# The rank-16 down-projection matmuls that fill the z columns of the shared PSUM bank

A Trainium2 kernel in raw Bass, reviewed for correctness before it was run.

## The reference

~~~python
import numpy as np
import jax
import jax.numpy as jnp
def _softmax(x, axis=-1):
    return jax.nn.softmax(x, axis=axis)
def _gelu(x):
    return jax.nn.gelu(x, approximate=True)
def _silu(x):
    return jax.nn.silu(x)
def _sigmoid(x):
    return jax.nn.sigmoid(x)
def _layernorm(x, axis=-1, eps=1e-05):
    m = jnp.mean(x, axis=axis, keepdims=True)
    v = jnp.var(x, axis=axis, keepdims=True)
    return (x - m) / jnp.sqrt(v + eps)
def _scatter_add(tgt, idx, src, axis=0):
    return tgt.at[idx].add(src)
def _segment_sum(src, seg, n):
    return jax.ops.segment_sum(src, seg, n)
kernel_name = 'mk_cond_resid_d2_seqx_r2_7e80f1'
def setup_inputs(seed: int=0):
    np.random.seed(seed)
    _w = jnp.asarray
    def _rec_inputs():
        import jax
        import jax.numpy as jnp
        _rk = jax.random.key(seed)
        x = -7.109e-05 + 0.9999 * jax.random.normal(jax.random.fold_in(_rk, 1), (64, 128, 2048), jnp.float32)
        _lenS = 128 - jax.random.randint(jax.random.fold_in(_rk, 7), (64,), 0, max(1, 128 // 4) + 1, jnp.int32)
        _lenS2 = 128 - jax.random.randint(jax.random.fold_in(_rk, 8), (64,), 0, max(1, 128 // 4) + 1, jnp.int32)
        itok_B_0_15 = jax.random.randint(jax.random.fold_in(_rk, 11), (64,), 0, 16, jnp.int32)
        itok_B_4_50 = jax.random.randint(jax.random.fold_in(_rk, 12), (64,), 4, 51, jnp.int32)
        return (x, itok_B_0_15, itok_B_4_50)
    x, itok_B_0_15, itok_B_4_50 = _rec_inputs()
    def _L0_cond_setup():
        import jax, jax.numpy as jnp
        import numpy as np
        NUM_CONDITIONS = 16
        IN_CH = 128
        OUT_CH = 128
        B = 64
        T = 2048
        key = jax.random.key(seed)
        k_x, k_w, k_c = jax.random.split(key, 3)
        x = jax.random.normal(k_x, (B, IN_CH, T), dtype=jnp.float32)
        bound = float(np.sqrt(6.0 / IN_CH))
        weights = jax.random.uniform(k_w, (NUM_CONDITIONS, IN_CH, OUT_CH), dtype=jnp.float32, minval=-bound, maxval=bound)
        condition = jax.random.randint(k_c, (B,), 0, NUM_CONDITIONS, dtype=jnp.int64)
        return {'x': x, 'weights': weights, 'condition': condition}
    _L0_cond_all = _L0_cond_setup()
    _L0_cond_in = {k: v for k, v in _L0_cond_all.items() if k in ('weights',)}
    del _L0_cond_all
    def _L1_cond_setup():
        import jax, jax.numpy as jnp
        import numpy as np
        RANK = 16
        ALPHA = 16.0
        SCALING = ALPHA / RANK
        key = jax.random.key(seed)
        k1, k2, k3, k4 = jax.random.split(key, 4)
        batch, n_tok, d_in, d_out, n_adapters, rank = (8, 1024, 2048, 2048, 64, RANK)
        x = jax.random.normal(k1, (batch, n_tok, d_in), dtype=jnp.float32)
        A = jax.random.normal(k2, (n_adapters, d_out, rank), dtype=jnp.float32) * 0.02
        B = jax.random.normal(k3, (n_adapters, rank, d_in), dtype=jnp.float32)
        adapter_ids = jax.random.randint(k4, (batch,), 0, n_adapters, dtype=jnp.int32)
        return {'x': x, 'A': A, 'B': B, 'adapter_ids': adapter_ids}
    _L1_cond_all = _L1_cond_setup()
    _L1_cond_in = {k: v for k, v in _L1_cond_all.items() if k in ('A', 'B')}
    del _L1_cond_all
    return {'x': x, 'itok_B_0_15': itok_B_0_15, 'itok_B_4_50': itok_B_4_50, 'L0_cond_weights': _L0_cond_in['weights'], 'L1_cond_A': _L1_cond_in['A'], 'L1_cond_B': _L1_cond_in['B']}
def reference(x, itok_B_0_15, itok_B_4_50, L0_cond_weights, L1_cond_A, L1_cond_B):
    import jax
    import jax.numpy as jnp
    def _L0_cond_ref(x, weights, condition):
        import jax, jax.numpy as jnp
        import numpy as np
        NUM_CONDITIONS = 16
        IN_CH = 128
        OUT_CH = 128
        B = 64
        T = 2048
        W = weights[condition]
        return jnp.einsum('bct,bcd->bdt', x, W)
    def _L1_cond_ref(x, A, B, adapter_ids):
        import jax, jax.numpy as jnp
        import numpy as np
        RANK = 16
        ALPHA = 16.0
        SCALING = ALPHA / RANK
        B_req = B[adapter_ids]
        A_req = A[adapter_ids]
        Bx = jnp.einsum('bni,bri->bnr', x, B_req)
        out = jnp.einsum('bnr,bor->bno', Bx, A_req)
        return out * SCALING
    x = x + _L0_cond_ref(x, L0_cond_weights, itok_B_0_15)
    x = x + _L1_cond_ref(x, L1_cond_A, L1_cond_B, itok_B_4_50)
    return x
_drawn_inputs = setup_inputs
def setup_inputs(seed=0):
    import zlib
    import numpy as np
    out = dict(_drawn_inputs(seed))
    spreads = {}
    factors = {}
    for name, (base, spread) in spreads.items():
        noise = np.random.default_rng([zlib.crc32(name.encode()), seed]).standard_normal(out[name].shape)
        drawn = base * np.exp(spread * noise) if base else spread * noise
        out[name] = jnp.asarray(drawn.astype(out[name].dtype))
    for name, factor in factors.items():
        out[name] = (out[name] * factor).astype(out[name].dtype)
    return out
~~~

## The kernel before

This version passed the check below.

~~~python
from contextlib import ExitStack
import concourse.bass as bass
from concourse import mybir
F32 = mybir.dt.float32
F32R = mybir.dt.float32r
I32 = mybir.dt.int32
ALU = mybir.AluOpType
AX = mybir.AxisListType
P = 128
BATCHES, CHANNELS, TIME = 64, 128, 2048
CONDITIONS = 16
RANK = 16
HL = 2 * RANK
TILE = 32
CHUNKS = TIME // P
UNITS = 4
IN_UNIT = CHUNKS // UNITS
UNIT = IN_UNIT * P
BLOCK = 32
QUADS = P // BLOCK
JS = UNIT // BLOCK
LEAVES = (3, 0, 1, 2)
BY_ACT, BY_DVE = LEAVES[0::2], LEAVES[1::2]
BODY = 4
TURNS = BATCHES // BODY
def live(count):
    return not (isinstance(count, int) and count <= 0)
def exists(b, last):
    return not (last and b >= BODY)
def cond_lora_residual(nc, x, cond_ids, adapter_ids, weights, lora, out):
    with ExitStack() as ctx:
        def sbuf(name, shape, dtype=F32):
            return ctx.enter_context(nc.sbuf_tensor(name, shape, dtype))
        def psum(name):
            return ctx.enter_context(nc.psum_tensor(name, [P, UNIT], F32))
        def sem(name):
            return ctx.enter_context(nc.semaphore(name))
        ident = sbuf("ident", [P, P])
        spread = sbuf("spread", [P, P // RANK, RANK])
        w_all = sbuf("w_all", [P, CONDITIONS, P])
        ids = sbuf("ids", [1, 2, BATCHES], I32)
        w_first = [sbuf(f"w_first{k}", [P, P]) for k in range(2)]
        x_in = [sbuf(f"x_in{k}", [P, TIME]) for k in range(BODY)]
        x_out = [sbuf(f"x_out{k}", [P, TIME]) for k in range(BODY)]
        m_sel = [sbuf(f"m_sel{k}", [P, P]) for k in range(BODY)]
        ab_in = [sbuf(f"ab_in{k}", [P, (CHUNKS + JS) * RANK]) for k in range(BODY)]
        a_hl = [sbuf(f"a_hl{i}", [P, JS, HL], F32R) for i in range(2)]
        at_turn = sbuf("at_turn", [P, JS, BLOCK])
        at = [sbuf(f"at{i}", [P, JS, BLOCK], F32R) for i in range(2)]
        ft = [[sbuf(f"ft{i}{u}", [P, UNIT]) for u in range(UNITS)] for i in range(2)]
        z_t = sbuf("z_t", [P, P])
        g_hi = sbuf("g_hi", [P, P], F32R)
        g_lo = sbuf("g_lo", [P, P], F32R)
        f_last = psum("f_last")
        f_bank = [[psum(f"f_bank{i}{u}") for u in range(UNITS - 1)] + [f_last] for i in range(2)]
        zg_bank = psum("zg_bank")
        z_ps = zg_bank[:, 0:P]
        g_ps = zg_bank[:, P:2 * P]
        ids_in = sem("ids_in")
        w_in = sem("w_in")
        w_first_in = [sem(f"w_first_in{k}") for k in range(2)]
        first_loaded = [sem(f"first_loaded{u}") for u in range(UNITS)]
        x_loaded = [sem(f"x_loaded{k}") for k in range(BODY)]
        ab_loaded = [sem(f"ab_loaded{k}") for k in range(BODY)]
        stored = [sem(f"stored{k}") for k in range(BODY)]
        ident_zeroed = sem("ident_zeroed")
        ident_made = sem("ident_made")
        constants_made = sem("constants_made")
        m_picked = sem("m_picked")
        a_rounded = sem("a_rounded")
        a_split = sem("a_split")
        a_turned = sem("a_turned")
        at_made = sem("at_made")
        f_made = sem("f_made")
        copied = sem("copied")
        z_done = sem("z_done")
        z_joined = sem("z_joined")
        g_done = sem("g_done")
        g_rounded = sem("g_rounded")
        g_split = sem("g_split")
        low_done = sem("low_done")
        act_evacuated = sem("act_evacuated")
        dve_evacuated = sem("dve_evacuated")
        def raw_a(k):
            return ab_in[k][:, CHUNKS * RANK:].rearrange("p (j r) -> p j r", r=RANK)
        block = ctx.enter_context(nc.Block())
        @block.sync
        def _(sp):
            def adapter_of(b):
                return sp.value_load(ids[0:1, 1, bass.ds(b, 1)], min_val=0, max_val=lora.shape[0] - 1)
            def load_x(k, b):
                sp.dma_start(x_in[k][:], x[b]).then_inc(x_loaded[k], 16)
            def load_ab(k, adapter):
                sp.dma_start(ab_in[k][:], lora[adapter]).then_inc(ab_loaded[k], 16)
            sp.dma_start(ids[0:1, 0, :], cond_ids).then_inc(ids_in, 16)
            sp.dma_start(ids[0:1, 1, :], adapter_ids).then_inc(ids_in, 16)
            for u in range(UNITS):
                cols = slice(UNIT * u, UNIT * (u + 1))
                sp.dma_start(x_in[0][:, cols], x[0, :, cols]).then_inc(first_loaded[u], 16)
            sp.wait_ge(ids_in, 32)
            for k in range(2):
                cond = sp.value_load(ids[0:1, 0, k:k + 1], min_val=0, max_val=CONDITIONS - 1)
                sp.dma_start(w_first[k][:], weights[cond]).then_inc(w_first_in[k], 16)
                load_ab(k, adapter_of(k))
                if k == 0:
                    load_x(1, 1)
            sp.dma_start(w_all[:], weights.rearrange("m c d -> c m d")).then_inc(w_in, 16)
            for k in range(2, BODY):
                load_x(k, k)
                load_ab(k, adapter_of(k))
            def turn(q, last):
                for k in range(BODY):
                    b = BODY * q + k
                    if not last:
                        sp.wait_ge(f_made, UNITS * (b + 1))
                        load_x(k, b + BODY)
                        adapter = adapter_of(b + BODY)
                        sp.wait_ge(z_done, b + 1)
                        sp.wait_ge(a_split, b + 1)
                        load_ab(k, adapter)
                    if not (last and k >= BODY - 2):
                        sp.wait_ge(act_evacuated, len(BY_ACT) * (b + 1))
                        sp.wait_ge(dve_evacuated, len(BY_DVE) * (b + 1))
                        sp.dma_start(out[b], x_out[k][:]).then_inc(stored[k], 16)
            turn(0, False)
            with sp.Fori(1, TURNS - 1) as q:
                turn(q, False)
            turn(TURNS - 1, True)
            for b in (BATCHES - 2, BATCHES - 1):
                for i, u in enumerate(LEAVES):
                    cols = slice(UNIT * u, UNIT * (u + 1))
                    if u in BY_ACT:
                        sp.wait_ge(act_evacuated, len(BY_ACT) * b + i // 2 + 1)
                    else:
                        sp.wait_ge(dve_evacuated, len(BY_DVE) * b + i // 2 + 1)
                    sp.dma_start(out[b, :, cols], x_out[b % BODY][:, cols]).then_inc(stored[b % BODY], 16)
            for k in range(BODY):
                sp.wait_ge(stored[k], 16 * (TURNS if k < BODY - 2 else TURNS - 1 + UNITS))
        @block.gpsimd
        def _(pool):
            nc.gpsimd.memset(ident[:], 0.0).then_inc(ident_zeroed, 1)
            pool.wait_ge(ident_zeroed, 1)
            nc.gpsimd.affine_select(out=ident[:], in_=ident[:], compare_op=ALU.not_equal, fill=1.0, base=0,
                                    pattern=[[-1, P]], channel_multiplier=1).then_inc(ident_made, 1)
            def pick_m(k, b):
                cond = pool.value_load(ids[0:1, 0, bass.ds(b, 1)], min_val=0, max_val=CONDITIONS - 1)
                nc.gpsimd.tensor_tensor(m_sel[k][:], w_all[:, cond, :], ident[:], ALU.add).then_inc(m_picked, 1)
            def round_a(k):
                nc.gpsimd.tensor_copy(a_hl[k % 2][:, :, 0:RANK], raw_a(k)).then_inc(a_rounded, 1)
            def rest_of_a(k, b):
                pool.wait_ge(a_rounded, b + 1)
                nc.gpsimd.tensor_tensor(a_hl[k % 2][:, :, RANK:HL], raw_a(k), a_hl[k % 2][:, :, 0:RANK],
                                        ALU.subtract).then_inc(a_split, 1)
            def place_at(k):
                nc.gpsimd.tensor_copy(at[k % 2][:], at_turn[:]).then_inc(at_made, 1)
            pool.wait_ge(ids_in, 32)
            pool.wait_ge(ident_made, 1)
            for k in range(2):
                pool.wait_ge(w_first_in[k], 16)
                nc.gpsimd.tensor_tensor(m_sel[k][:], w_first[k][:], ident[:], ALU.add).then_inc(m_picked, 1)
            for k in range(2):
                pool.wait_ge(ab_loaded[k], 16)
                round_a(k)
                rest_of_a(k, k)
            pool.wait_ge(a_turned, 1)
            place_at(0)
            pool.wait_ge(w_in, 16)
            pick_m(2, 2)
            def turn(q, last):
                for k in range(BODY):
                    b = BODY * q + k
                    if exists(k + 3, last):
                        if live(UNITS * b):
                            pool.wait_ge(f_made, UNITS * b)
                        if exists(k + 2, last):
                            pool.wait_ge(a_turned, b + 1)
                            pool.wait_ge(ab_loaded[(k + 2) % BODY], 16 * (q + (k + 2) // BODY + 1))
                        pick_m((k + 3) % BODY, b + 3)
                    if exists(k + 2, last):
                        if not exists(k + 3, last):
                            pool.wait_ge(a_turned, b + 1)
                            pool.wait_ge(ab_loaded[(k + 2) % BODY], 16 * TURNS)
                        round_a((k + 2) % BODY)
                        pool.wait_ge(a_turned, b + 2)
                        if live(b):
                            pool.wait_ge(low_done, b)
                        rest_of_a((k + 2) % BODY, b + 2)
                        place_at(k + 1)
                if last:
                    pool.wait_ge(a_turned, BATCHES)
                    pool.wait_ge(low_done, BATCHES - 2)
                    place_at(BODY - 1)
            turn(0, False)
            with pool.Fori(1, TURNS - 1) as q:
                turn(q, False)
            turn(TURNS - 1, True)
        @block.scalar
        def _(act):
            def copy_unit(k, u, b):
                act.wait_ge(f_made, UNITS * b + u + 1)
                nc.scalar.copy(ft[k % 2][u][:], f_bank[k % 2][u][:]).then_inc(copied, 1)
            def evacuate(k, u):
                nc.scalar.copy(x_out[k][:, UNIT * u:UNIT * (u + 1)], f_bank[k % 2][u][:]).then_inc(act_evacuated, 1)
            for u in range(UNITS):
                copy_unit(0, u, 0)
            for u in range(UNITS - 1):
                copy_unit(1, u, 1)
            def turn(q, last):
                for k in range(BODY):
                    b = BODY * q + k
                    if live(q):
                        act.wait_ge(stored[k], 16 * q)
                    act.wait_ge(low_done, b + 1)
                    for u in BY_ACT:
                        evacuate(k, u)
                    if exists(k + 1, last):
                        copy_unit(k + 1, UNITS - 1, b + 1)
                    if exists(k + 2, last):
                        for u in range(UNITS - 1):
                            copy_unit(k + 2, u, b + 2)
            turn(0, False)
            with act.Fori(1, TURNS - 1) as q:
                turn(q, False)
            turn(TURNS - 1, True)
        @block.vector
        def _(dve):
            def evacuate(k, u):
                nc.vector.tensor_copy(x_out[k][:, UNIT * u:UNIT * (u + 1)], f_bank[k % 2][u][:]).then_inc(dve_evacuated, 1)
            def turn_a(k, b):
                dve.wait_ge(a_split, b + 1)
                if live(b):
                    dve.wait_ge(at_made, b)
                nc.vector.transpose(at_turn[:], a_hl[k % 2][:].bitcast(F32)).then_inc(a_turned, 1)
            def join_z(b):
                dve.wait_ge(z_done, b + 1)
                nc.vector.tensor_copy(z_t[:], z_ps).then_inc(z_joined, 1)
            def split_g(b):
                dve.wait_ge(g_done, b + 1)
                nc.vector.tensor_copy(g_hi[:], g_ps).then_inc(g_rounded, 1)
                dve.wait_ge(g_rounded, b + 1)
                nc.vector.tensor_tensor(g_lo[:], g_ps, g_hi[:], ALU.subtract).then_inc(g_split, 1)
            dve.wait_ge(ident_made, 1)
            first_halves = ident[:].rearrange("k (m t r) -> k t r m", t=TILE // RANK, r=RANK)[:, 0:1]
            nc.vector.tensor_reduce(spread[:], first_halves.to_broadcast([P, P // RANK, RANK, P // TILE]),
                                    AX.X, ALU.add).then_inc(constants_made, 1)
            turn_a(0, 0)
            join_z(0)
            split_g(0)
            def turn(q, last):
                for k in range(BODY):
                    b = BODY * q + k
                    if live(q):
                        dve.wait_ge(stored[k], 16 * q)
                    dve.wait_ge(low_done, b + 1)
                    for u in BY_DVE:
                        evacuate(k, u)
                    if exists(k + 1, last):
                        turn_a(k + 1, b + 1)
                        join_z(b + 1)
                        split_g(b + 1)
            turn(0, False)
            with dve.Fori(1, TURNS - 1) as q:
                turn(q, False)
            turn(TURNS - 1, True)
        @block.tensor
        def _(pe):
            def mix_unit(k, u, b, turns):
                k = k % BODY
                if isinstance(b, int) and b == 0:
                    pe.wait_ge(first_loaded[u], 16)
                elif u == 0:
                    pe.wait_ge(x_loaded[k], 16 * (turns - (k == 0)))
                if u == 0:
                    pe.wait_ge(m_picked, b + 1)
                before = b - 1 if u == UNITS - 1 else b - 2
                if live(before + 1):
                    if u in BY_ACT:
                        pe.wait_ge(act_evacuated, len(BY_ACT) * before + BY_ACT.index(u) + 1)
                    else:
                        pe.wait_ge(dve_evacuated, len(BY_DVE) * before + BY_DVE.index(u) + 1)
                for c in range(IN_UNIT):
                    last = nc.tensor.matmul(f_bank[k % 2][u][:, P * c:P * (c + 1)],
                                            x_in[k][:, UNIT * u + P * c:UNIT * u + P * (c + 1)], m_sel[k][:],
                                            start=(c == 0), stop=(c == IN_UNIT - 1), skip_group_check=True)
                last.then_inc(f_made, 1)
            def sum_z(k, units, b, turns):
                if units[0] == 0:
                    pe.wait_ge(ab_loaded[k % BODY], 16 * turns)
                for u in units:
                    pe.wait_ge(copied, UNITS * b + u + 1)
                    for c in range(IN_UNIT):
                        first = RANK * (IN_UNIT * u + c)
                        last = nc.tensor.matmul(z_ps[TILE * c:TILE * (c + 1), :],
                                                ab_in[k % BODY][:, first:first + TILE],
                                                ft[k % 2][u][:, P * c:P * (c + 1)],
                                                start=(u == 0), stop=(u == UNITS - 1))
                if units[-1] == UNITS - 1:
                    last.then_inc(z_done, 1)
            def spread_z(b):
                pe.wait_ge(z_joined, b + 1)
                nc.tensor.matmul(g_ps, spread[:].rearrange("k n r -> k (n r)"), z_t[:],
                                 start=True, stop=True).then_inc(g_done, 1)
            def add_low_rank(k, b):
                pe.wait_ge(at_made, b + 1)
                for made, part in ((g_rounded, g_hi), (g_split, g_lo)):
                    pe.wait_ge(made, b + 1)
                    for c in range(IN_UNIT):
                        for u in range(UNITS):
                            rows = slice(BLOCK * u, BLOCK * (u + 1))
                            js = slice(c * (P // BLOCK), (c + 1) * (P // BLOCK))
                            last = nc.tensor.matmul(f_bank[k % 2][u][:, P * c:P * (c + 1)],
                                                    at[k % 2][rows, js, :].rearrange("m j i -> m (j i)"), part[rows, :],
                                                    start=False, stop=(part is g_lo and c == IN_UNIT - 1),
                                                    skip_group_check=True)
                last.then_inc(low_done, 1)
            pe.wait_ge(ident_made, 1)
            pe.wait_ge(constants_made, 1)
            for u in range(UNITS):
                mix_unit(0, u, 0, 1)
            mix_unit(1, 0, 1, 1)
            sum_z(0, (0, 1, 2, 3), 0, 1)
            mix_unit(1, 1, 1, 1)
            spread_z(0)
            mix_unit(1, 2, 1, 1)
            def turn(q, last):
                for k in range(BODY):
                    b = BODY * q + k
                    add_low_rank(k, b)
                    if exists(k + 1, last):
                        sum_z(k + 1, (0, 1, 2), b + 1, q + (k + 1) // BODY + 1)
                        mix_unit(k + 1, 3, b + 1, q + (k + 1) // BODY + 1)
                    if exists(k + 2, last):
                        mix_unit(k + 2, 0, b + 2, q + (k + 2) // BODY + 1)
                    if exists(k + 1, last):
                        sum_z(k + 1, (3,), b + 1, q + (k + 1) // BODY + 1)
                    if exists(k + 2, last):
                        mix_unit(k + 2, 1, b + 2, q + (k + 2) // BODY + 1)
                    if exists(k + 1, last):
                        spread_z(b + 1)
                    if exists(k + 2, last):
                        mix_unit(k + 2, 2, b + 2, q + (k + 2) // BODY + 1)
            turn(0, False)
            with pe.Fori(1, TURNS - 1) as q:
                turn(q, False)
            turn(TURNS - 1, True)
_INS = ['x', 'itok_B_0_15', 'itok_B_4_50', 'L0_cond_weights']
def laid_out_b(b):
    n = b.shape[0]
    return b.reshape(n, RANK, CHUNKS, P).transpose(0, 3, 2, 1).reshape(n, P, CHUNKS * RANK)
def laid_out_a(a):
    n = a.shape[0]
    return a.reshape(n, UNITS, JS, BLOCK, RANK).transpose(0, 1, 3, 2, 4).reshape(n, P, JS * RANK)
def kernel(**inputs):
    import numpy as np
    import concourse.bacc as bacc
    from concourse.bass_utils import run_bass_kernel_spmd
    nc = bacc.Bacc("TRN2", target_bir_lowering=False, num_devices=1)
    given = {name: np.asarray(inputs[name]) for name in _INS}
    given["lora"] = np.concatenate([laid_out_b(np.asarray(inputs["L1_cond_B"])),
                                    laid_out_a(np.asarray(inputs["L1_cond_A"]))], axis=2)
    arrays, args = {}, []
    for name, a in given.items():
        if name.startswith("itok"):
            a = a.reshape(1, -1)
        a = np.ascontiguousarray(a)
        arrays[f"in_{name}"] = a
        args.append(nc.dram_tensor(f"in_{name}", a.shape, mybir.dt.from_np(a.dtype), kind="ExternalInput").ap())
    out = nc.dram_tensor("out", (BATCHES, P, TIME), F32, kind="ExternalOutput").ap()
    cond_lora_residual(nc, *args, out)
    result = run_bass_kernel_spmd(nc, [arrays], core_ids=[0])
    turned = result.results[0]["out"].reshape(BATCHES, P, CHUNKS, CHANNELS)
    return np.ascontiguousarray(turned.transpose(0, 3, 2, 1)).reshape(BATCHES, CHANNELS, TIME)
~~~

## The change

Each of the four chunk matmuls in `sum_z` multiplies a block of the adapter's B by the evacuated activations and places its partial z in its own 32-partition quadrant. Only 16 of those 32 rows carry the rank, so the change narrows the stationary operand to `RANK` columns and the output to `RANK` partitions. The matmuls then stop computing the second half of each quadrant, which holds the neighbouring chunk's B columns and which the `spread` matrix weights with zero.

~~~diff
--- before.py
+++ after.py
@@ -289,10 +289,10 @@
                 for u in units:
                     pe.wait_ge(copied, UNITS * b + u + 1)
                     for c in range(IN_UNIT):
                         first = RANK * (IN_UNIT * u + c)
-                        last = nc.tensor.matmul(z_ps[TILE * c:TILE * (c + 1), :],
-                                                ab_in[k % BODY][:, first:first + TILE],
+                        last = nc.tensor.matmul(z_ps[TILE * c:TILE * c + RANK, :],
+                                                ab_in[k % BODY][:, first:first + RANK],
                                                 ft[k % 2][u][:, P * c:P * (c + 1)],
                                                 start=(u == 0), stop=(u == UNITS - 1))
                 if units[-1] == UNITS - 1:
                     last.then_inc(z_done, 1)
~~~

## The check

The check is the build for the chip, then a run in the instruction-level simulator with its race detector on. The run must end, and the outputs must be finite and agree with the reference within bounds. The ways it can end:

A. it passes
B. a data race: two accesses to the same memory (SBUF, PSUM or DRAM) that nothing orders, a PSUM bank conflict among them
C. a semaphore race: a wait that different increments can meet, or an increment or clear that is not ordered with a wait and can change what the wait sees
D. deadlock or hang: instructions wait on each other for ever, whether the build finds the cycle, the simulator stops, or the run times out
E. NaN or inf turns up in an output or on the way
F. wrong values: finite, but they differ from the reference by more than the check allows
G. a read of memory that was never written or still holds another tile's data, or an access out of bounds
H. the build refuses the kernel: no space, an operand or instruction that the hardware rules do not allow, or a check of the builder such as low-precision accumulation
I. the chip stops the program with an error

## The review, before the run

**Partitions of `z_ps`: the place that deserves the least trust.** `zg_bank` is a whole bank, and `z_ps` is its columns 0–127 on all 128 partitions. Before the change, c = 0..3 wrote partitions 0–31, 32–63, 64–95 and 96–127, so every row was defined. Now `z_ps[TILE * c:TILE * c + RANK, :]` writes only 0–15, 32–47, 64–79 and 96–111. Partitions 16–31, 48–63, 80–95 and 112–127 lose their only writer.

No other instruction fills those rows:
- `spread_z` writes `g_ps`, which is columns 128–255.
- No memset touches the bank.
- The seven f banks plus `zg_bank` use all eight banks, so nothing aliases it.
- `start=(u == 0)` clears written-bits, not data. The Trainium skill's "PSUM — Partial Sum Buffer" says a write covering part of a quadrant leaves the data of the inactive partitions untouched.

**The reader was not narrowed.** `join_z` still runs `nc.vector.tensor_copy(z_t[:], z_ps)` over [128, 128]. In `join_z(0)` it copies 64 partitions × 128 columns that were never written. The simulator holds NaN there, so half of `z_t` is NaN.

**Does the zero weighting hide it?** `first_halves` keeps t = 0 of `"k (m t r) -> k t r m"`. So `spread[k, n, r]` is 1 only when k % 32 == r with r < 16, and rows with k % 32 ≥ 16 are all zero. `spread_z` contracts over all 128 partitions, so each element of g gains 64 terms of 0 × NaN, which are NaN. All of `g_ps` becomes NaN.

`g_hi` and `g_lo` inherit it, and `add_low_rank` adds them into every column of the four f banks. Every element of batch 0's output would be NaN, and later batches repeat it because those rows are never filled. Previously the same rows held finite cross terms and 0 × finite was harmless. A chip with finite leftovers in PSUM could hide this; the simulator does not.

**Which letter.** The root is a read of never-written PSUM (G). The simulator fills such memory with NaN rather than tracking it, so the visible failure should be a NaN on the way, at the `tensor_copy` into `z_t` or the spread matmul (E).

**Checked and found safe**
- Useful values: rows 32c + r still receive B chunk 4u + c against `ft` chunk c, summed over u. The weights for the wanted rows are unchanged.
- Index range: `first` reaches 240, and 240 + 16 = 256 is the end of the B part. The old slice ran on into A columns.
- Matmul rules: M = 16 at output partitions 0, 32, 64 and 96 keeps each quadrant start; K = 128 and N = 128 fit one bank.
- Accumulation: the four c groups are in different quadrants, so one group's `start` does not clear another's bits. g begins after z has stopped, with its own `start=True`.
- Counts: `last` is still u = 3, c = 3, and `z_done` rises once per batch against `dve.wait_ge(z_done, b + 1)` and SP's same wait.
- Reuse of `z_ps`: `sum_z(b+1)` follows `spread_z(b)`, which waits `z_joined` at b + 1.
- Bank sharing: DVE's reads of `g_ps` end before the next `sum_z`, because `add_low_rank` waits `g_split` at b + 1.
- Reuse of `ab_in`: `load_ab` still waits `z_done` and `a_split`. The PE reads fewer bytes than before, so no new overlap arises.
- Deadlock: no wait, increment or instruction order changed.

Chances: A 4%, B 1%, C 1%, D 1%, E 56%, F 2%, G 32%, H 2%, I 1%.

Forecast: E.

## The result

The version read memory that it had not written, or went out of bounds.

~~~text
RuntimeError: Attempt to read data for psum tensor zg_bank (id: 8) accessed memory that's partially uninitialized
~~~

## The repair

A later version passed the same check. Against the failing version:

~~~diff
--- before.py
+++ after.py
@@ -239,6 +239,7 @@
                 nc.vector.tensor_copy(g_hi[:], g_ps).then_inc(g_rounded, 1)
                 dve.wait_ge(g_rounded, b + 1)
                 nc.vector.tensor_tensor(g_lo[:], g_ps, g_hi[:], ALU.subtract).then_inc(g_split, 1)
+            nc.vector.memset(z_ps, 0.0).then_inc(constants_made, 1)
             dve.wait_ge(ident_made, 1)
             first_halves = ident[:].rearrange("k (m t r) -> k t r m", t=TILE // RANK, r=RANK)[:, 0:1]
             nc.vector.tensor_reduce(spread[:], first_halves.to_broadcast([P, P // RANK, RANK, P // TILE]),
@@ -314,7 +315,7 @@
                                                     skip_group_check=True)
                 last.then_inc(low_done, 1)
             pe.wait_ge(ident_made, 1)
-            pe.wait_ge(constants_made, 1)
+            pe.wait_ge(constants_made, 2)
             for u in range(UNITS):
                 mix_unit(0, u, 0, 1)
             mix_unit(1, 0, 1, 1)
~~~

## Which parts matter

Each of these was run through the same check:

- only the part of the repair at lines 242 to 242 (from `dve.wait_ge(ident_made, 1)`) of the failing version: passed the check
- only the part of the repair at lines 317 to 317 (from `pe.wait_ge(constants_made, 1)`) of the failing version: deadlocked ("DeadlockException: Deadlock detected! / simulate(): machine quiescent with 22 timeline(s) still parked — deadlock: /   core 0 I-1147: parked on SemWait { wait: SyncWait { sync_type: semaphore, id: 122, ant_name: Some("constants_made"), wait_mode: sem_ge_imm, wait_value: Some(2), wait_reg: None }, receive_overhead_ns: 12 }")

## Why

**The fault.** The change narrowed the output of each z matmul to `z_ps[TILE * c:TILE * c + RANK, :]`. With `TILE` = 32 and `RANK` = 16, c = 0..3 now write partitions 0–15, 32–47, 64–79 and 96–111. The old slice `z_ps[TILE * c:TILE * (c + 1), :]` covered all 128.

Partitions 16–31, 48–63, 80–95 and 112–127 of columns 0–127 are left without a writer. The only other writer of `zg_bank` is `spread_z`, which writes `g_ps`, columns 128–255. The flag `start=(u == 0)` does not help: it clears written-bits and stores nothing in rows the matmul does not address.

The reader kept its old shape. `join_z` still runs `nc.vector.tensor_copy(z_t[:], z_ps)` over all 128 partitions, so half of what it reads was never written.

**How the message comes about.** On the PE, `sum_z(0, (0, 1, 2, 3), 0, 1)` runs to its end and raises `z_done`. On the DVE, `join_z(0)` follows `turn_a(0, 0)`, passes `dve.wait_ge(z_done, b + 1)` and copies `z_ps`. This is the first read of `zg_bank` in the program. The other readers, in `split_g`, read only `g_ps`, wait for `g_done` and come later.

Sixty-four of the 128 partitions read there are unwritten, which fits "partially uninitialized" on `zg_bank`. The message does not name the instruction, so `join_z(0)` is inferred from this order. The refusal comes at the read, before the spread matmul could multiply anything.

**The repair.** The line that removes the fault is `nc.vector.memset(z_ps, 0.0).then_inc(constants_made, 1)`; alone it passed the check. The matmuls never address the 64 spare rows, so one memset serves all 64 batches.

It is a cure and not only a silencer. The spare rows now hold a finite zero, and `spread` weights them with zero because it keeps only t = 0 of each 32-row group. The wanted rows are overwritten by the u = 0 matmuls, so the memset does not alter them.

The change of `pe.wait_ge(constants_made, 1)` to 2 is not needed for the check. With the memset alone, the memset is the DVE's first instruction, so it brings `constants_made` to 1 and the old wait places it before the PE's z matmuls. The PE's read of `spread` is still ordered: `spread_z` waits for `z_joined`, and the DVE raises that in `join_z`, which comes after the `tensor_reduce` that fills `spread`. The value 2 restores the plain meaning that both constants are ready.

**The wait alone deadlocks.** The waiter is the PE's `constants_made` wait, placed before its first `mix_unit`. The only increment is the one `tensor_reduce` on the DVE, placed before `turn_a(0, 0)`, so the value stops at 1. The DVE later needs `z_done` in `join_z(0)`, which `sum_z` raises only after the PE's wait. Everything downstream parks.

**Not settled.** No run shows the output with the uninitialised-read check off. Narrowing the reader and the contraction to the written rows was not run either. Those rows lie in four separate partition blocks, so it would take several instructions, and matmuls from different row tiles into one bank and quadrant must not overlap on a chip.

## On a chip

Possibly: the Trainium skill's "PSUM — Partial Sum Buffer" says PSUM data persists between kernels of one process and reads zero in the first kernel of a fresh one, so the spare rows would hold whatever was left there. By the code, `spread` weights those rows with zero, so zeros or other finite leftovers would do no harm, while a NaN or infinity pattern would be expected to put NaN into g and then into the outputs. No chip run is shown.

## The review in hindsight

The review named the cause exactly: the four unwritten half-quadrants, and `join_z` still copying all of `z_ps`. It then chose E instead of G. The step that went wrong is "The simulator fills such memory with NaN rather than tracking it". The review gives no support for it; the tool's message shows that the read of an uninitialised PSUM region is itself refused.

The code's order fits this. The copy in `join_z(0)` comes before the spread matmul and before anything reaches an output, so a check for unwritten memory made at that read speaks before a check on the values computed from it. Having written "The root is a read of never-written PSUM (G)", the review should have given more weight to a refusal at that read. It did name the `tensor_copy` into `z_t`, but expected a NaN report there or at the spread matmul.

Nothing shown contradicts the rest, including the points that the zero rows of `spread` had made the old finite cross terms harmless and that finite leftovers could hide the fault on a chip.

## What to carry to other kernels

When a producer's output slice is narrowed, list every reader of the buffer and check that each one still reads only written rows. A zero weight makes finite filler harmless, but it does not make unwritten memory legal to read: here the simulator refused the read itself. If the reader must keep its full width, a zero fill before the loop is one remedy. Check that no later instruction writes the spare rows, and that a wait orders the fill before the first matmul into that bank and before the first read. Check the fill's increment and the wait together: here the fill passed with the old wait because it was the DVE's first increment of `constants_made`, while raising the wait alone deadlocked.
